# A change to a kernel

A Trainium2 kernel in raw Bass. Each change is traced through the code before it is run; then its result is given, and at the end why.

## The inputs

From the reference program:

~~~python
kernel_name = 'mk_conv_seq_d4_conv_nchw256_r2_b2a622'
~~~

The reference program's inputs, by name, type and shape:

~~~text
x: float32 [4, 128, 32, 32]
L0_conv_Wq: float32 [32, 128]
L0_conv_Wk: float32 [32, 128]
L0_conv_Wv: float32 [32, 128]
L0_conv_Wp: float32 [128, 32]
L1_conv_w1: float32 [32, 128]
L1_conv_bn1_g: float32 [32]
L1_conv_bn1_b: float32 [32]
L1_conv_bn1_m: float32 [32]
L1_conv_bn1_v: float32 [32]
L1_conv_woff: float32 [27, 32, 3, 3]
L1_conv_boff: float32 [27]
L1_conv_w2: float32 [32, 32, 3, 3]
L1_conv_dcn_b: float32 [32]
L1_conv_bn2_g: float32 [32]
L1_conv_bn2_b: float32 [32]
L1_conv_bn2_m: float32 [32]
L1_conv_bn2_v: float32 [32]
L1_conv_w3: float32 [128, 32]
L1_conv_bn3_g: float32 [128]
L1_conv_bn3_b: float32 [128]
L1_conv_bn3_m: float32 [128]
L1_conv_bn3_v: float32 [128]
L2_conv_wq: float32 [16, 128]
L2_conv_bq: float32 [16]
L2_conv_wk: float32 [16, 128]
L2_conv_bk: float32 [16]
L2_conv_wv: float32 [128, 128]
L2_conv_bv: float32 [128]
L2_conv_gamma: float32 [1, 128, 1, 1]
L3_conv_gn_w: float32 [128]
L3_conv_gn_b: float32 [128]
L3_conv_Wq: float32 [128, 128]
L3_conv_bq: float32 [128]
L3_conv_Wk: float32 [128, 128]
L3_conv_bk: float32 [128]
L3_conv_Wv: float32 [128, 128]
L3_conv_bv: float32 [128]
L3_conv_Wp: float32 [128, 128]
L3_conv_bp: float32 [128]
~~~

## The kernel

This version passes the check below. Parts that the changes do not touch are left out, as marked.

~~~python
import numpy as np
import concourse.bass as bass
from concourse import mybir
from contextlib import ExitStack
BATCH, C, H, W = 4, 128, 32, 32
N = H * W
P = 128
TILES = N // P
ROWS = P // W
HALF = 512
R = 32
QK2 = C // 8
TAPS = 9
CORNERS = 4
GROUP = C // 32
EPS = 1e-5
CELLS = H + 1
# ... lines 18 to 21 left out
OFFS = 3 * TAPS
# ... lines 23 to 42 left out
def build(nc, x_dram, weights_dram, out_dram):
# ... lines 44 to 48 left out
    with ctx:
        def sb(name, shape, dt=fp32):
            return ctx.enter_context(nc.sbuf_tensor(name, shape, dt))
        def sem(name):
            return ctx.enter_context(nc.semaphore(name))
        tables = [nc.dram_tensor(f"cell_table{n}", (TABLE, CORNERS * R), fp32).ap() for n in range(2)]
        wts = sb("wts", [P, WIDTH])
        def wt(name, rows=P):
            a, b = AT[name]
            return wts[0:rows, a:b]
# ... lines 59 to 70 left out
        inv = sb("inv", [P, TILES])
        oT = sb("oT", [P, TILES, C])
# ... lines 73 to 76 left out
        bn_s = sb("bn_s", [P, 3])
        bn_t = sb("bn_t", [P, 3])
        cells = sb("cells", [P, CELLS, CELLS])
        tabS = sb("tabS", [P, BATCH, TCHUNKS, P])
        x3s = y = cells[:, :, :].rearrange("p a b -> p (a b)")[:, 0:N]
        offs4 = h2_full = x2_sum = sb("offs4_h2_full_x2_sum", [P, N])
        probsT = sb("probsT", [P, N])
        at = 0
        coordinates = []
        for width in (OFFS, YX, YX, YX, YX, TAPS, TAPS):
            coordinates.append(probsT[:, at:at + TILES * width].rearrange("p (t k) -> p t k", k=width))
            at += TILES * width
        offs, yx, low, frac, rest, mask, mexp = coordinates
# ... lines 90 to 92 left out
        corner_w = sb("corner_w", [P, BATCH, TILES, TAPS * CORNERS])
        got = sb("got", [P, TILES, TAPS, CORNERS * R])
        weighed = sb("weighed", [P, TAPS, CORNERS * R])
# ... lines 96 to 107 left out
        v3T = sb("v3T", [P, TILES, C])
        u3 = sb("u3", [P, C])
        bvp3 = sb("bvp3", [P, C])
# ... lines 111 to 114 left out
        inv3 = sb("inv3", [P, TILES])
        probs = sb("probs", [P, 2, N])
        d4, inv0 = probs[:, 0, :], probs[:, 1, :]
        o3T = h3[:, :].rearrange("p (t c) -> p t c", c=C)
        def pb(name, width):
            return ctx.enter_context(nc.psum_tensor(name, [P, width], fp32))
        xs, xq, ys, yy = pb("xs", N), pb("xq", N), pb("ys", N), pb("yy", N)
        xo, xp = xq[:, 0:HALF], xq[:, HALF:N]
        yo, yt = yy[:, 0:HALF], yy[:, HALF:N]
# ... lines 124 to 130 left out
        x_ready, q_mm, q_high, q_ready, k_mm, k_high, k_ready, v_mm, v_ready = ({
            n: sem(f"{what}_{n}") for n in (0, 2)} for what in (
            "x_ready",
            "q_mm", "q_high", "q_ready",
            "k_mm", "k_high", "k_ready",
            "v_mm", "v_ready"))
        s_mm, max_done, shift_ready, shift_mm, shift_done, t_mm, exp_done, o_mm = ({
            n: sem(f"{what}_{n}") for n in (0, 2)} for what in (
            "s_mm", "max_done",
# ... lines 140 to 146 stand in the diff
        d_mm = sem("d_mm")
        inv0_done = sem("inv0_done")
        inv0_mm = sem("inv0_mm")
        wp_mm = sem("wp_mm")
        x1_ready = sem("x1_ready")
        conv1_mm = sem("conv1_mm")
        cells_done = sem("cells_done")
# ... lines 154 to 159 left out
        corner_ready = sem("corner_ready")
        tab_mm = sem("tab_mm")
        tab_copied = sem("tab_copied")
# ... lines 163 to 193 left out
        inv3_done = sem("inv3_done")
# ... lines 195 to 197 left out
        o3_mm = sem("o3_mm")
        o3_norm = sem("o3_norm")
# ... lines 200 to 205 left out
        def quarter(c, n=1):
            return slice(c * R, (c + n) * R)
        @block.sync
        def _(sp):
# ... lines 210 to 213 left out
            with sp.Fori(0, BATCH // 2) as i:
                for n, table in enumerate(tables):
                    sp.wait_ge(tab_copied, 6 * i + 3 * n + 3)
# ... lines 217 to 233 left out
        def _(pool):
            rows_pair = rows_all[:, :, :].rearrange("p (a n) k -> p a n k", n=2)
            with pool.Fori(0, BATCH // 2) as i:
                for n, table in enumerate(tables):
# ... lines 238 to 242 left out
                    for t in range(TILES):
                        pool.wait_ge(slot_free, 2 * TILES * i + TILES * n + t + 1)
                        pool.sem_inc(pool_go, 1)
                        for k in range(TAPS):
                            at = t * TAPS + k
                            nc.gpsimd.indirect_dma_start(
                                got[:, t, k, :], None, table,
                                bass.IndirectOffsetOnAxis(ap=rows_cur[:, n, at:at + 1], axis=0)).then_inc(got_sem[t], 16)
        @block.tensor
        def _(pe):
# ... lines 253 to 280 left out
            def l0_values_in(i, h):
                for j in range(h * TILES // 2, (h + 1) * TILES // 2):
                    last = nc.tensor.matmul(xo[:, j * R:(j + 1) * R], xcur[:, j * P:(j + 1) * P], wt("wv0"),
# ... lines 284 to 286 left out
            def l0_scores(i, t):
                if t == 0:
                    pe.wait_ge(q_ready[0], i + 1)
# ... lines 290 to 292 left out
                scores(0, i, t, (xs, ys)[t % 2])
# ... lines 294 to 296 left out
            def l0_shifted(i, j):
# ... lines 298 to 302 left out
                shifted_scores(0, i, j, (ys, xs)[j % 2])
            def l0_parts(to, g, v):
                for bank, at in halves(to):
                    for c in range(4):
                        j = g * 4 + c
                        last = nc.tensor.matmul(bank[quarter(c), :], v(j), expT[:, j, at],
                                                start=g == 0, stop=g == TILES // 4 - 1)
                return last
            def l0_denominators(i):
                pe.wait_ge(exp_done[0], TILES * i + TILES - 1)
                l0_parts(ys, 0, lambda j: wt("ones0"))
                pe.wait_ge(exp_done[0], TILES * i + TILES)
                l0_parts(ys, 1, lambda j: wt("ones0")).then_inc(d4_mm, 1)
            def l0_values(i):
                l0_parts(xs, 0, lambda j: vT[:, j, C - R:C])
                l0_parts(xs, 1, lambda j: vT[:, j, C - R:C]).then_inc(o_mm[0], 1)
            def l0_end(i, samples_too):
                pe.wait_ge(d4_copied, i + 1)
                for t in range(TILES):
                    last = nc.tensor.matmul(ys[:, t:t + 1], d4[:, t * P:(t + 1) * P], wt("dsum"), start=True, stop=True)
                last.then_inc(d_mm, 1)
                if samples_too:
                    l1_turn(0, 3, xo)
# ... lines 326 to 328 left out
                for t in range(TILES):
                    last = nc.tensor.matmul(ys[:, t * P:(t + 1) * P], inv[:, t:t + 1].to_broadcast([P, P]), ident,
                                            start=True, stop=True)
                last.then_inc(inv0_mm, 1)
            def l1_conv1(i, h):
                nc.tensor.matmul((yt, yo)[h][:, :], wt("w1"),
                                 xall[:, bass.ds(i, 1), h * HALF:(h + 1) * HALF].rearrange("p b n -> p (b n)"),
                                 start=True, stop=True).then_inc(conv1_mm, 1)
            def l1_offsets(i, h):
                pe.wait_ge(cells_done, 2 * CORNERS * i + 2 * CORNERS)
                for n, (a, b) in enumerate(PLACES):
                    last = nc.tensor.matmul((yt, yo)[h][quarter(n), :], wt("woff")[:, quarter(n)],
# ... lines 341 to 355 stand in the diff
                        rows = P if k < TCHUNKS - 1 else TLAST
                        last = nc.tensor.transpose(bank[0:rows, (k - a) * P:(k - a + 1) * P],
                                                   flat[:, k * P:k * P + rows], ident)
                    last.then_inc(tab_mm, 1)
            def l1_turn(i, t, bank):
                pe.wait_ge(sample_ready, TILES * i + t + 1)
                if t:
                    pe.wait_ge(st_copied, TILES * i + t)
                for g in range(TURNS):
                    last = nc.tensor.transpose(bank[0:TR, g * P:(g + 1) * P], samples[:, t % 2, g * TR:(g + 1) * TR], ident)
                last.then_inc(st_mm, 1)
            def l1_conv2(i, h):
                pe.wait_ge(st_copied, TILES * i + (TILES // 2) * (h + 1))
                bank, at = halves(ys)[h]
                for g in range(TURNS):
                    last = nc.tensor.matmul(bank, wt("w2", TR)[:, g * P:(g + 1) * P], samplesT[:, g, at],
                                            start=g == 0, stop=g == TURNS - 1)
                if h:
                    last.then_inc(w2_mm, 1)
            def l1_conv3(i):
                pe.wait_ge(h2_split, i + 1)
                project(ys, w3_stack[:, :], h2_stack, w3_mm)
            def l2_q(i):
                pe.wait_ge(x_ready[2], i + 1)
                project(ys, wt("wq2"), x2, q_mm[2])
            def l2_k(i):
                project(xq, wt("wk2"), x2, k_mm[2])
            def l2_v(i):
                for j in range(TILES):
                    last = nc.tensor.matmul(xs[:, j * C:(j + 1) * C], x2[:, j * P:(j + 1) * P], wt("wv2"),
                                            start=True, stop=True)
                last.then_inc(v_mm[2], 1)
            def l2_scores(i, t):
                if t == 0:
                    pe.wait_ge(q_ready[2], i + 1)
# ... lines 391 to 399 left out
                shifted_scores(2, i, j, (xs, xq)[j % 2])
            def l2_values(i, t):
# ... lines 402 to 412 stand in the diff
                pe.wait_ge(mom_ready, i + 1)
                nc.tensor.matmul(yo[:, 0:2], wt("gavg"), mom[:, :], start=True, stop=True).then_inc(g_mm, 1)
# ... lines 415 to 417 left out
            def l3_k(i):
                project(ys, wt("wk3"), h3, k3_mm)
            def l3_values_in(i):
                pe.wait_ge(q3_ready, i + 1)
                for j in range(TILES):
                    last = nc.tensor.matmul(yy[:, j * C:(j + 1) * C], h3[:, j * P:(j + 1) * P], u3[:, :],
                                            start=True, stop=True)
                last.then_inc(v3_mm, 1)
            def l3_scores(i, t, pair):
                if t == 0:
                    pe.wait_ge(k3_ready, i + 1)
                for to, at in halves(pair):
                    last = nc.tensor.matmul(to, q3[:, t * P:(t + 1) * P], k3[:, at], start=True, stop=True)
                last.then_inc(s3_mm, 1)
            def l3_turn(i, t, h, bank):
                if h and bank is yt:
# ... lines 434 to 438 left out
                for j in range(TILES // 2):
                    at = (h * TILES // 2 + j) * P
                    last = nc.tensor.transpose(bank[:, j * P:(j + 1) * P], probs[:, t % 2, at:at + P], ident)
                last.then_inc(pt_mm, 1)
            def l3_values(i, t):
                pe.wait_ge(pt_act, TILES * i + t + 1)
                pe.wait_ge(pt_dve, TILES * i + t + 1)
                if t:
                    pe.wait_ge(o3_norm, TILES * i + t)
                for j in range(TILES):
                    last = nc.tensor.matmul(yo[:, 0:C], probsT[:, j * P:(j + 1) * P], v3T[:, j, :],
                                            start=j == 0, stop=j == TILES - 1)
                last.then_inc(o3_mm, 1)
            def l3_end(i):
                pe.wait_ge(o3_norm, TILES * i + TILES)
# ... lines 454 to 460 stand in the diff
                for t in range(TILES):
                    l0_scores(a, t)
                    if t in (3, 4):
                        l0_values_in(a, t - 3)
                    if b is not None and t in (1, 2):
                        l1_conv1(b, t - 1)
                    if b is not None and t == 6:
                        l1_offsets(b, 0)
                if b is not None:
                    l1_offsets(b, 1)
                l0_shift(a)
# ... lines 472 to 480 stand in the diff
                l0_denominators(a)
                if samples_too:
                    l1_turn(0, 1, xo)
                l0_values(a)
                if samples_too:
                    l1_turn(0, 2, xo)
                l0_end(a, samples_too)
                if b is not None:
                    pe.wait_ge(tab_copied, 3 * b + 3)
                if following is not None:
                    l0_project(following)
            def second_loop_step(a, b, c):
                L3, L2, SAMPLES = a is not None, b is not None, c is not None
                score_banks = (ys, ys) if L2 else (ys, xs)
                turn_banks = (yt, yt) if L2 else (yt, xp)
                if L2:
                    l2_q(b)
# ... lines 498 to 503 stand in the diff
                    l3_project(a)
                    if L2:
                        pe.wait_ge(q_ready[2], b + 1)
                    l3_k(a)
                    l3_values_in(a)
                if L2:
                    l2_scores(b, 0)
                if L3:
                    l3_scores(a, 0, ys)
                if L2:
# ... lines 514 to 519 stand in the diff
                        l3_turn(a, t, 0, turn_banks[0])
                    if L2 and t == 3:
                        shift_rows(2, b, xq)
                    if L3 and L2 and t + 1 < TILES:
                        l3_scores(a, t + 1, ys)
                    if L3 and not L2 and t + 2 < TILES:
                        l3_scores(a, t + 2, score_banks[t % 2])
                    if SAMPLES and t > 3:
                        if L3:
                            pe.wait_ge(o3_norm, TILES * a + t)
                        l1_turn(c, t - 4, yo)
                    if L3:
# ... lines 532 to 537 stand in the diff
                                l2_shifted(b, n - 6)
                            else:
                                l2_values(b, n - 14)
                    if SAMPLES and t > 3:
                        pe.wait_ge(st_copied, TILES * c + t - 3)
                    if L3:
                        l3_values(a, t)
                if SAMPLES:
                    l1_turn(c, 4, yt)
                    l1_turn(c, 5, yt)
                if L3:
                    l3_end(a)
                if L2:
                    for n in range(2, TILES):
                        l2_values(b, n)
                        if SAMPLES and n == 2:
                            l1_turn(c, 6, yt)
                            if L3:
                                pe.wait_ge(y_ready, a + 2)
                            l1_conv2(c, 0)
                        if SAMPLES and n == 3:
                            l1_turn(c, 7, yt)
                        if SAMPLES and n == 4:
                            l1_conv2(c, 1)
                        if SAMPLES and n == 6:
# ... lines 563 to 565 left out
            l0_project(0)
            first_loop_step(0, None, 1)
            pe.wait_ge(weights_in, 16)
# ... lines 569 to 592 stand in the diff
            second_loop_step(BATCH - 2, BATCH - 1, None)
            second_loop_step(BATCH - 1, None, None)
        @block.scalar
        def _(act):
            def copy(to, bank):
                return nc.scalar.activation(to, bank, ACT.Copy)
# ... lines 599 to 601 left out
            def shift_copy(L, i, bank):
                act.wait_ge(shift_mm[L], i + 1)
                copy(q_stack[quarter(3), :], bank[quarter(3), :]).then_inc(shift_done[L], 1)
            def l0_project(i):
                act.wait_ge(q_mm[0], i + 1)
                nc.scalar.activation(q_stack[0:3 * R, :], xq[0:3 * R, :], ACT.Copy, scale=float(R) ** -0.5)\
# ... lines 608 to 610 left out
            def l0_values_in(i):
                act.wait_ge(v_mm[0], i + 1)
                copy(vT[:, :, C - R:C], xo[:, 0:TILES * R].rearrange("p (j r) -> p j r", r=R)).then_inc(v_ready[0], 1)
            def l0_end(i):
                act.wait_ge(o_mm[0], i + 1)
# ... lines 616 to 630 stand in the diff
                                     bias=wt("boff")).then_inc(off4_copied, 1)
# ... lines 632 to 639 stand in the diff
                    copy(to, bank[0:rows, 0:(b - a) * P].rearrange("p (k d) -> p k d", d=P)).then_inc(tab_copied, 1)
            def l1_turn(i, t, bank):
                act.wait_ge(st_mm, TILES * i + t + 1)
                copy(samplesT[:, :, t * P:(t + 1) * P],
                     bank[0:TR, 0:TURNS * P].rearrange("p (g n) -> p g n", g=TURNS)).then_inc(st_copied, 1)
            def l1_conv2(i):
                act.wait_ge(w2_mm, i + 1)
                for to in (h2_full, h2_stack):
                    nc.scalar.activation(to[:, :], ys[:, :], ACT.Relu, bias=bn_t[:, 1:2], scale=bn_s[:, 1:2])\
                        .then_inc(h2_high, 1)
            def l1_end(i):
                act.wait_ge(x2_added, i + 1)
                nc.scalar.activation(x2[:, :], x2_sum[:, :], ACT.Relu, bias=bn_t[:, 2:3]).then_inc(x_ready[2], 1)
            def l1_keep(i):
                copy(xall[:, bass.ds(i, 1), :].rearrange("p b n -> p (b n)"), x2[:, :]).then_inc(x2_copied, 1)
            def l2_q(i):
                act.wait_ge(q_mm[2], i + 1)
                nc.scalar.activation(q_stack[0:3 * R, :], ys[0:3 * R, :], ACT.Identity, bias=wt("bq2")[0:3 * R, :])\
                    .then_inc(q_high[2], 1)
            def l2_k(i):
# ... lines 660 to 665 stand in the diff
            def l3_norm(i):
                act.wait_ge(gaff_ready, i + 1)
                nc.scalar.activation(h3[:, :], x3[:, :], ACT.Identity, bias=gbias[:, :], scale=gscale[:, :])\
                    .then_inc(h3_ready, 1)
            def l3_residual(i):
                act.wait_ge(y_out, 16 * i + 16)
                nc.scalar.activation(x3s[:, :], x3[:, :], ACT.Identity, bias=bp3s[:, :], scale=2.0 ** -0.5)\
                    .then_inc(h3_ready, 1)
            def l3_q(i):
                act.wait_ge(q3_mm, i + 1)
                nc.scalar.activation(q3[:, :], yy[:, :], ACT.Identity, bias=bq3s[:, :], scale=float(C) ** -0.5)\
                    .then_inc(q3_ready, 1)
            def l3_k(i):
                act.wait_ge(k3_mm, i + 1)
                nc.scalar.activation(k3[:, :], ys[:, :], ACT.Identity, bias=wt("bk3")).then_inc(k3_ready, 1)
            def l3_exp(i, t, pair):
                act.wait_ge(max3_done, TILES * i + t + 1)
                if t >= 2:
                    act.wait_ge(pt_mm, 2 * TILES * i + 2 * (t - 1))
                nc.scalar.activation(probs[:, t % 2, :], pair[:, :], ACT.Exp, bias=neg_max3[:, t:t + 1],
                                     accum_out=denom3[:, t:t + 1]).then_inc(exp3_done, 1)
# ... lines 687 to 695 stand in the diff
                shift_copy(0, a, xs)
                if b is not None:
                    l1_offsets(b, 1)
                for j in range(TILES):
                    exponentials(0, a, j, (ys, xs)[j % 2])
# ... lines 701 to 707 stand in the diff
                if following is not None:
                    l0_next(following)
                l0_end(a)
                if samples_too:
                    l1_turn(0, 2, xo)
                    l1_turn(0, 3, xo)
                if following is not None:
                    l0_project(following)
            def second_loop_step(a, b, c):
# ... lines 717 to 722 stand in the diff
                    l2_k(b)
                if L3:
# ... lines 725 to 727 left out
                if L2:
                    l1_keep(b)
                if L3:
# ... lines 731 to 736 stand in the diff
                        l1_turn(c, t - 4, yo)
                    if L3:
                        l3_turn(a, t, yt if L2 else xp)
                    if L2 and 3 <= t < 7:
                        exponentials(2, b, 2 * t - 6, xs)
                    if L3 and t + 1 < TILES:
# ... lines 743 to 752 stand in the diff
            act.wait_ge(weights0_in, 16)
            l0_project(0)
# ... lines 755 to 759 left out
            for b in range(2, BATCH):
                act.wait_ge(x_in[b], 16)
# ... lines 762 to 780 stand in the diff
                second_loop_step(i, i + 1, i + 2)
            second_loop_step(BATCH - 2, BATCH - 1, None)
            second_loop_step(BATCH - 1, None, None)
        @block.vector
        def _(dve):
            def low_part(stack, c, bank, n, before, high, done, op=ALU.add):
                dve.wait_ge(high, n)
                nc.vector.scalar_tensor_tensor(stack[quarter(c), :], bank[quarter(c), :], before,
                                               stack[quarter(c), :].bitcast(fp32), op, ALU.subtract).then_inc(done, 1)
# ... lines 790 to 793 left out
            def shift_parts(L, i):
                dve.drain()
                nc.vector.tensor_copy(shift[:, :, 0:1], neg_max[:, :].rearrange("p (t a) -> p t a", a=1))
                dve.drain()
                nc.vector.tensor_tensor(shift[:, :, 1:2], neg_max[:, :].rearrange("p (t a) -> p t a", a=1),
                                        shift[:, :, 0:1], ALU.subtract).then_inc(shift_ready[L], 1)
            def l0_project(i):
                low_part(q_stack, 2, xq, i + 1, float(R) ** -0.5, q_high[0], q_ready[0], ALU.mult)
                low_part(k_stack, 1, yy, i + 1, 0.0, k_high[0], k_ready[0])
            def l0_denominators(i, samples_too):
                dve.wait_ge(d4_mm, i + 1)
                nc.vector.tensor_copy(d4, ys[:, :]).then_inc(d4_copied, 1)
                if samples_too:
                    l1_samples(0, 3)
                dve.wait_ge(d_mm, i + 1)
                nc.vector.reciprocal(inv[:, :], ys[:, 0:TILES]).then_inc(inv0_done, 1)
                if samples_too:
                    l1_samples(0, 4)
            def l0_end(i):
                dve.wait_ge(inv0_mm, i + 1)
                nc.vector.tensor_copy(inv0, ys[:, :])
                dve.drain()
                dve.wait_ge(wp_mm, i + 1)
                nc.vector.tensor_tensor(inv0, xs[:, :], inv0, ALU.mult)
# ... lines 818 to 826 stand in the diff
                                        wt("base").rearrange("p (t k) -> p t k", k=YX), ALU.add)
                dve.drain()
                nc.vector.tensor_scalar(yx[:, :, :], yx[:, :, :], -1.0, float(H), ALU.max, ALU.min)
                dve.drain()
                nc.vector.tensor_scalar(low[:, :, :], yx[:, :, :], 0.5, ROUND, ALU.add, ALU.add)
                dve.drain()
                nc.vector.tensor_scalar(low[:, :, :], low[:, :, :], ROUND, None, ALU.subtract)
                dve.drain()
                nc.vector.scalar_tensor_tensor(rows_all[:, bass.ds(i, 1), :].rearrange("p b (t k) -> p (b t) k", k=TAPS),
                                               low[:, :, 0:TAPS], float(CELLS), low[:, :, TAPS:YX],
                                               ALU.mult, ALU.add).then_inc(rows_ready, 1)
                nc.vector.scalar_tensor_tensor(frac[:, :, :], yx[:, :, :], 1.0, low[:, :, :], ALU.add, ALU.subtract)
                dve.drain()
                nc.vector.tensor_scalar(rest[:, :, :], frac[:, :, :], -1.0, 1.0, ALU.mult, ALU.add)
                dve.wait_ge(mask_exp, i + 1)
                nc.vector.tensor_scalar(mask[:, :, :], mexp[:, :, :], 1.0, None, ALU.add)
                dve.drain()
                nc.vector.reciprocal(mask[:, :, :], mask[:, :, :])
                dve.drain()
                for dy, part in enumerate((rest, frac)):
                    nc.vector.tensor_tensor(wy[:, dy, :, :], part[:, :, 0:TAPS], mask[:, :, :], ALU.mult)
                dve.drain()
                for c in range(CORNERS):
                    part = (rest, frac)[c % 2]
                    to = corner_w[:, bass.ds(i, 1), :, :].rearrange("p b t (k c) -> p (b t k) c", c=CORNERS)[:, :, c]
                    last = nc.vector.tensor_tensor(to.rearrange("p (t k) -> p t k", k=TAPS), wy[:, c // 2, :, :],
                                                   part[:, :, TAPS:YX], ALU.mult)
                last.then_inc(corner_ready, 1)
            def l1_weigh(i, t):
                dve.wait_ge(got_sem[t], 16 * TAPS * (i + 1))
                w = corner_w[:, bass.ds(i, 1), t, :].rearrange("p b k -> p (b k)")
                nc.vector.tensor_tensor(weighed[:, :, :].rearrange("p k (c r) -> p (k c) r", r=R),
                                        got[:, t, :, :].rearrange("p k (c r) -> p (k c) r", r=R),
                                        w.rearrange("p (k a) -> p k a", a=1).to_broadcast([P, TAPS * CORNERS, R]),
                                        ALU.mult).then_inc(slot_free, 1)
                dve.drain()
                if t == TILES - 1:
                    dve.sem_inc(table_free, 1)
            def l1_add(i, t):
# ... lines 866 to 870 left out
                dve.drain()
            def l1_samples(i, t):
                l1_weigh(i, t)
                l1_add(i, t)
            def l1_conv2(i):
                dve.wait_ge(h2_high, 2 * i + 2)
                nc.vector.tensor_tensor(h2_stack[quarter(2, 2), :], h2_full[quarter(2, 2), :],
                                        h2_stack[quarter(2, 2), :].bitcast(fp32), ALU.subtract).then_inc(h2_split, 1)
            def l1_end(i):
                dve.wait_ge(w3_mm, i + 1)
                nc.vector.scalar_tensor_tensor(x2_sum[:, :], ys[:, :], bn_s[:, 2:3],
                                               xall[:, bass.ds(i, 1), :].rearrange("p b n -> p (b n)"),
                                               ALU.mult, ALU.add).then_inc(x2_added, 1)
            def l2_v(i):
                dve.wait_ge(v_mm[2], i + 1)
                nc.vector.tensor_tensor(vT[:, :, 0:C], xs[:, :].rearrange("p (j c) -> p j c", c=C),
                                        wt("bv2").rearrange("p (a c) -> p a c", a=1).to_broadcast([P, TILES, C]),
                                        ALU.add).then_inc(v_ready[2], 1)
# ... lines 889 to 897 stand in the diff
                nc.vector.scalar_tensor_tensor(x3[:, :], xs[:, :], wt("gamma"),
                                               xall[:, bass.ds(i, 1), :].rearrange("p b n -> p (b n)"), ALU.mult,
                                               ALU.add).then_inc(x3_ready, 1)
            def l3_moments(i):
                dve.drain()
                for h in range(2):
                    nc.vector.bn_stats(stats[:, h, :], x3[:, h * HALF:(h + 1) * HALF])
                dve.drain()
                nc.vector.bn_aggr(mom[:, :], stats[:, :, :].rearrange("p h s -> p (h s)"))
                dve.drain()
                nc.vector.scalar_tensor_tensor(mom[:, 1:2], mom[:, 0:1], mom[:, 0:1], mom[:, 1:2], ALU.mult,
                                               ALU.add).then_inc(mom_ready, 1)
            def l3_norm(i):
                dve.wait_ge(g_mm, i + 1)
                nc.vector.tensor_copy(gmom[:, :], yo[:, 0:2])
                dve.drain()
                nc.vector.tensor_scalar(gsq[:, :], gmom[:, 0:1], gmom[:, 0:1], EPS, ALU.mult, ALU.subtract)
                dve.drain()
                nc.vector.tensor_tensor(gvar[:, :], gmom[:, 1:2], gsq[:, :], ALU.subtract).then_inc(gvar_ready, 1)
                dve.wait_ge(gstd_ready, i + 1)
                nc.vector.reciprocal(gscale[:, :], gstd[:, :])
                dve.drain()
                nc.vector.tensor_tensor(gscale[:, :], gscale[:, :], wt("gn_w"), ALU.mult)
                dve.drain()
                nc.vector.tensor_tensor(gbias[:, :], gmom[:, 0:1], gscale[:, :], ALU.mult)
                dve.drain()
                nc.vector.tensor_tensor(gbias[:, :], wt("gn_b"), gbias[:, :], ALU.subtract).then_inc(gaff_ready, 1)
            def l3_values_in(i):
                dve.wait_ge(v3_mm, i + 1)
                nc.vector.tensor_tensor(v3T[:, :, :], yy[:, :].rearrange("p (j c) -> p j c", c=C),
                                        bvp3[:, :].rearrange("p (a c) -> p a c", a=1).to_broadcast([P, TILES, C]),
# ... lines 929 to 933 left out
            def l3_turn(i, t):
                dve.wait_ge(pt_mm, 2 * TILES * i + 2 * t + 1)
                nc.vector.tensor_copy(probsT[:, 0:HALF], yt[:, :]).then_inc(pt_dve, 1)
# ... lines 937 to 946 stand in the diff
                nc.vector.scalar_tensor_tensor(y[:, :], ys[:, :], 2.0 ** -0.5, x3s[:, :], ALU.mult,
                                               ALU.add).then_inc(y_ready, 1)
            def first_loop_step(a, b, following, samples_too=False):
                for t in range(TILES):
# ... lines 951 to 957 stand in the diff
                l0_denominators(a, samples_too)
                l0_end(a)
                if following is not None:
                    l0_project(following)
            def second_loop_step(a, b, c):
                L3, L2, SAMPLES = a is not None, b is not None, c is not None
                if L3:
                    l3_moments(a)
                    l3_norm(a)
                if L2:
                    low_part(q_stack, 2, ys, b + 1, wt("bq2")[quarter(2), :], q_high[2], q_ready[2])
                    low_part(k_stack, 1, xq, b + 1, wt("bk2")[quarter(1), :], k_high[2], k_ready[2])
                    l2_v(b)
                if L3:
                    l3_values_in(a)
                if L2:
                    maximum(2, b, 0, xq)
                if L3:
                    l3_max(a, 0, ys)
                if L2:
                    maximum(2, b, 1, xs)
                for t in range(TILES):
                    if L3:
                        l3_turn(a, t)
                    if SAMPLES and t >= 3:
                        l1_weigh(c, t - 3)
                    if L3:
# ... lines 985 to 1004 stand in the diff
                    if SAMPLES:
                        l1_samples(c, 6)
                    for n in range(2, TILES):
                        l2_values(b, n)
                        if SAMPLES and n == 2:
                            l1_samples(c, 7)
                        if SAMPLES and n == 4:
                            l1_conv2(c)
                        if SAMPLES and n == 6:
                            l1_end(c)
                    l2_end(b)
            nc.vector.memset(cells[:, :, :], 0.0)
            nc.vector.memset(shift[:, :, :], 0.0)
            nc.vector.memset(vT[:, :, C:C + 1], 1.0)
# ... lines 1019 to 1024 left out
            nc.vector.tensor_copy(k_stack[quarter(3), :], wt("ones")[quarter(3), :].to_broadcast([R, N]))
# ... lines 1026 to 1032 left out
            nc.vector.tensor_scalar(bq3s[:, :], wt("bq3"), float(C) ** -0.5, None, ALU.mult)
            nc.vector.tensor_scalar(bp3s[:, :], wt("bp3"), 2.0 ** -0.5, None, ALU.mult)
            dve.drain()
            for c in (1, 3):
                nc.vector.tensor_tensor(w3_stack[quarter(c), :], wt("w3")[quarter(c), :],
                                        w3_stack[quarter(c), :].bitcast(fp32), ALU.subtract)
            dve.wait_ge(setup_sqrt, 1)
            nc.vector.reciprocal(bn_s[:, :], bn_std[:, :])
            dve.drain()
            nc.vector.tensor_tensor(bn_s[:, :], bn_s[:, :], wt("bn_g"), ALU.mult)
            dve.drain()
            nc.vector.tensor_tensor(bn_t[:, :], wt("bn_m"), bn_s[:, :], ALU.mult)
            dve.drain()
            nc.vector.tensor_tensor(bn_t[:, :], wt("bn_b"), bn_t[:, :], ALU.subtract)
            dve.drain()
            nc.vector.scalar_tensor_tensor(bn_t[:, 1:2], bn_s[:, 1:2], wt("dcn_b"), bn_t[:, 1:2], ALU.mult,
# ... lines 1049 to 1051 left out
            with dve.Fori(0, BATCH - 2) as i:
                first_loop_step(i + 1, i, i + 2)
            dve.wait_ge(corner_ready, 1)
# ... lines 1055 to 1062 stand in the diff
            with dve.Fori(0, BATCH - 2) as i:
                second_loop_step(i, i + 1, i + 2)
            second_loop_step(BATCH - 2, BATCH - 1, None)
            second_loop_step(BATCH - 1, None, None)
def pack(a):
# ... lines 1068 to 1084 left out
    for n, (name, k) in enumerate((("bn_g", "g"), ("bn_b", "b"), ("bn_m", "m"), ("bn_v", "v"))):
# ... lines 1086 to 1088 left out
    order = [2 * k for k in range(TAPS)] + [2 * k + 1 for k in range(TAPS)] + list(range(YX, OFFS))
    woff = a["L1_conv_woff"][order]
    to = np.zeros((CORNERS, R, 4, R), np.float32)
    for n, (oy, ox) in enumerate(PLACES):
        for c in range(CORNERS):
            ky, kx = oy + c // 2, ox + c % 2
            if (oy == 0 or ky == 2) and (ox == 0 or kx == 2):
                to[c, :, n, :OFFS] = woff[:, :, ky, kx].T
    put("woff", to.reshape(P, -1))
    put("boff", column(a["L1_conv_boff"][order]))
    put("osum", np.concatenate([np.eye(R, OFFS)] * 4, axis=0))
    p, t, k = np.arange(P)[:, None, None], np.arange(TILES)[None, :, None], np.arange(TAPS)[None, None, :]
    by, bx = t * ROWS + p // W - 1 + k // 3, p % W - 1 + k % 3 + 0 * t
# ... lines 1102 to 1111 left out
    put("bv2", np.broadcast_to(a["L2_conv_bv"], (P, C)))
# ... lines 1113 to 1119 left out
    put("bv3", np.broadcast_to(column(a["L3_conv_bv"]), (C, P)))
# ... lines 1121 to 1137 left out
~~~

## The check

Each version is built for the chip and then run in the instruction-level simulator with its race detector on. The run must end, and the outputs must be finite and agree with the reference within bounds. A version can fail by a data race, a semaphore race, a deadlock, NaN or inf, wrong values, a read of memory that it has not written, or a refusal by the build. The simulator fills memory that was never written with NaN and refuses most reads of bytes that still belong to an earlier tile. The race detector takes semaphore waits and drains, with what follows from them, as order. Queue order serves between TensorE's matmuls and transposes, except in the row-tile case below; on another engine it does not order a compute instruction's write after an earlier compute instruction's read, whatever the distance. It also counts as data races, when nothing orders them, two engines on one PSUM bank and 32-partition quadrant, reads included; two matmuls from different row tiles of one tiling mode into one bank and quadrant; and two Pool instructions in which different Q7 cores both read or both write the same 16 partitions, the cores being counted from each operand's start partition. A wait on an engine's compute instruction covers its earlier compute instructions. Most reads of SBUF or PSUM bytes last written under another tensor's name are refused, padding included.

## Change 1, to the kernel above

~~~diff
--- before.py
+++ after.py
@@ -140,7 +140,9 @@
             "shift_ready", "shift_mm", "shift_done",
             "t_mm", "exp_done",
             "o_mm"))
+        inv2_done = sem("inv2_done")
         o_norm = sem("o_norm")
+        o_last = sem("o_last")
         ot_mm = sem("ot_mm")
         d4_mm, d4_copied = sem("d4_mm"), sem("d4_copied")
         o4_copied = sem("o4_copied")
@@ -341,15 +343,15 @@
                                             cells[:, h * H // 2 + a:(h + 1) * H // 2 + a, b:b + W],
                                             start=True, stop=True)
                 last.then_inc(off4_mm, 1)
-            def l1_offsets_turn(i):
+            def l1_offsets_turn(i, bank):
                 pe.wait_ge(off4_copied, 2 * i + 2)
                 for t in range(TILES):
-                    last = nc.tensor.matmul(xp[:, t * OFFS:(t + 1) * OFFS], offs4[:, t * P:(t + 1) * P], wt("osum"),
+                    last = nc.tensor.matmul(bank[:, t * OFFS:(t + 1) * OFFS], offs4[:, t * P:(t + 1) * P], wt("osum"),
                                             start=True, stop=True)
                 last.then_inc(off_mm, 1)
-            def l1_table(i):
+            def l1_table(i, third):
                 flat = cells[:, :, :].rearrange("p a b -> p (a b)")
-                for n, (bank, a, b) in enumerate(TABLE_BANKS):
+                for n, (bank, a, b) in enumerate(((yt, 0, 4), (yo, 4, 8), (third, 8, 9))):
                     if n == 2:
                         pe.wait_ge(off_read, i + 1)
                     for k in range(a, b):
@@ -402,11 +404,14 @@
                 if t == 0:
                     pe.wait_ge(exp_done[2], TILES * i + TILES)
                 if t >= 2:
-                    pe.wait_ge(o_norm, TILES * i + t - 1)
+                    pe.wait_ge(o_norm, (TILES - 1) * i + t - 1)
                 weigh_values(2, t, (xo, xp)[t % 2][:, 0:C + 1], C)
             def l2_end(i):
                 for t in range(TILES):
-                    pe.wait_ge(o_norm, TILES * i + t + 1)
+                    if t < TILES - 1:
+                        pe.wait_ge(o_norm, (TILES - 1) * i + t + 1)
+                    else:
+                        pe.wait_ge(o_last, i + 1)
                     last = nc.tensor.transpose(xs[:, t * P:(t + 1) * P], oT[:, t, :], ident)
                 last.then_inc(ot_mm, 1)
             def l3_groups(i):
@@ -454,7 +459,6 @@
                 for t in range(TILES):
                     last = nc.tensor.transpose(ys[:, t * P:(t + 1) * P], o3T[:, t, :], ident)
                 last.then_inc(ot3_mm, 1)
-            TABLE_BANKS = ((yt, 0, 4), (yo, 4, 8), (xp, 8, 9))
             def first_loop_step(a, b, following, samples_too=False):
                 if b is not None:
                     pe.wait_ge(x1_ready, b + 1)
@@ -472,9 +476,9 @@
                 for j in range(TILES):
                     l0_shifted(a, j)
                     if b is not None and j == 1:
-                        l1_offsets_turn(b)
+                        l1_offsets_turn(b, xp)
                     if b is not None and j == 4:
-                        l1_table(b)
+                        l1_table(b, xp)
                 pe.wait_ge(v_ready[0], a + 1)
                 if samples_too:
                     l1_turn(0, 0, xo)
@@ -498,6 +502,9 @@
                     l2_k(b)
                 if L3:
                     l3_groups(a)
+                if L2 and not L3:
+                    pe.wait_ge(q_ready[2], b + 1)
+                    l1_offsets_turn(BATCH - 1, ys)
                 if L2:
                     l2_v(b)
                 if L3:
@@ -514,6 +521,8 @@
                     pe.wait_ge(v_ready[2], b + 1)
                     l2_scores(b, 1)
                 for t in range(TILES):
+                    if L2 and not L3 and t == 3:
+                        pe.wait_ge(tab_copied, 3 * BATCH)
                     if L3:
                         if not L2 and t == 0:
                             l3_scores(a, 1, xs)
@@ -532,6 +541,8 @@
                         l3_turn(a, t, 1, turn_banks[1])
                     if L2:
                         for n in (2 * t, 2 * t + 1):
+                            if not L3 and n == 4:
+                                l1_table(BATCH - 1, ys)
                             if t < 3:
                                 l2_scores(b, n + 2)
                             elif t < 7:
@@ -569,24 +580,21 @@
             with pe.Fori(0, BATCH - 2) as i:
                 first_loop_step(i + 1, i, i + 2)
             first_loop_step(BATCH - 1, BATCH - 2, None, samples_too=True)
+            l1_turn(0, 4, xo)
             pe.wait_ge(x1_ready, BATCH)
+            l1_conv1(BATCH - 1, 0)
             nc.tensor.matmul(ys[:, 0:C], wt("wvT3"), wt("wp3"), start=True, stop=True)
             nc.tensor.matmul(ys[:, C:2 * C], wt("bv3"), wt("wp3"), start=True, stop=True).then_inc(setup_pe, 1)
-            for h in range(2):
-                l1_conv1(BATCH - 1, h)
-            l1_turn(0, 4, xo)
             l1_turn(0, 5, xo)
-            for h in range(2):
-                l1_offsets(BATCH - 1, h)
+            l1_conv1(BATCH - 1, 1)
             l1_turn(0, 6, xo)
             pe.wait_ge(setup_act, 2)
             l1_conv2(0, 0)
             l1_turn(0, 7, xo)
-            l1_offsets_turn(BATCH - 1)
             l1_conv2(0, 1)
-            l1_table(BATCH - 1)
+            for h in range(2):
+                l1_offsets(BATCH - 1, h)
             l1_conv3(0)
-            pe.wait_ge(tab_copied, 3 * BATCH)
             second_loop_step(None, 0, 1)
             with pe.Fori(0, BATCH - 2) as i:
                 second_loop_step(i, i + 1, i + 2)
@@ -616,15 +624,14 @@
                 copy(o4, xs[:, :]).then_inc(o4_copied, 1)
             def l0_next(i):
                 copy(xcur[:, :], xall[:, bass.ds(i, 1), :].rearrange("p b n -> p (b n)")).then_inc(x_ready[0], 1)
-            def l1_cells(i):
-                for h, bank in enumerate((yt, yo)):
-                    act.wait_ge(conv1_mm, 2 * i + h + 1)
-                    for c in range(CORNERS):
-                        dy, dx = c // 2, c % 2
-                        at = slice(1 - dy + h * H // 2, 1 - dy + (h + 1) * H // 2)
-                        nc.scalar.activation(cells[quarter(c), at, 1 - dx:1 - dx + W],
-                                             bank[quarter(c), :].rearrange("p (a b) -> p a b", b=W), ACT.Relu,
-                                             bias=bn_t[quarter(c), 0:1], scale=bn_s[quarter(c), 0:1]).then_inc(cells_done, 1)
+            def l1_cells(i, h):
+                act.wait_ge(conv1_mm, 2 * i + h + 1)
+                for c in range(CORNERS):
+                    dy, dx = c // 2, c % 2
+                    at = slice(1 - dy + h * H // 2, 1 - dy + (h + 1) * H // 2)
+                    nc.scalar.activation(cells[quarter(c), at, 1 - dx:1 - dx + W],
+                                         (yt, yo)[h][quarter(c), :].rearrange("p (a b) -> p a b", b=W), ACT.Relu,
+                                         bias=bn_t[quarter(c), 0:1], scale=bn_s[quarter(c), 0:1]).then_inc(cells_done, 1)
             def l1_offsets(i, h):
                 act.wait_ge(off4_mm, 2 * i + h + 1)
                 nc.scalar.activation(offs4[:, h * HALF:(h + 1) * HALF], (yt, yo)[h][:, :], ACT.Identity,
@@ -632,8 +639,8 @@
             def l1_mask(i):
                 act.wait_ge(off_read, i + 1)
                 nc.scalar.activation(mexp[:, :, :], offs[:, :, YX:OFFS], ACT.Exp, scale=-1.0).then_inc(mask_exp, 1)
-            def l1_table(i):
-                for n, (bank, a, b) in enumerate(((yt, 0, 4), (yo, 4, 8), (xp, 8, 9))):
+            def l1_table(i, third):
+                for n, (bank, a, b) in enumerate(((yt, 0, 4), (yo, 4, 8), (third, 8, 9))):
                     rows = P if n < 2 else TLAST
                     act.wait_ge(tab_mm, 3 * i + n + 1)
                     to = tabS[0:rows, bass.ds(i, 1), a:b, :].rearrange("p i k d -> p (i k) d")
@@ -660,6 +667,10 @@
                 act.wait_ge(k_mm[2], i + 1)
                 nc.scalar.activation(k_stack[0:3 * R, :], xq[0:3 * R, :], ACT.Identity, bias=wt("bk2")[0:3 * R, :])\
                     .then_inc(k_high[2], 1)
+            def l2_values(i, t):
+                act.wait_ge(inv2_done, TILES * i + t + 1)
+                nc.scalar.activation(oT[:, t, :], (xo, xp)[t % 2][:, 0:C], ACT.Copy, scale=inv[:, t:t + 1])\
+                    .then_inc(o_norm, 1)
             def l3_deviation(i):
                 act.wait_ge(gvar_ready, i + 1)
                 nc.scalar.activation(gstd[:, :], gvar[:, :], ACT.Sqrt).then_inc(gstd_ready, 1)
@@ -687,9 +698,14 @@
             def l3_turn(i, t, bank):
                 act.wait_ge(pt_mm, 2 * TILES * i + 2 * t + 2)
                 copy(probsT[:, HALF:N], bank[:, :]).then_inc(pt_act, 1)
+            def l3_values(i, t):
+                act.wait_ge(o3_mm, TILES * i + t + 1)
+                act.wait_ge(inv3_done, TILES * i + t + 1)
+                nc.scalar.activation(o3T[:, t, :], yo[:, 0:C], ACT.Copy, scale=inv3[:, t:t + 1]).then_inc(o3_norm, 1)
             def first_loop_step(a, b, following, samples_too=False):
                 if b is not None:
-                    l1_cells(b)
+                    for h in range(2):
+                        l1_cells(b, h)
                 l0_values_in(a)
                 if b is not None:
                     l1_offsets(b, 0)
@@ -701,7 +717,7 @@
                     if b is not None and j == 3:
                         l1_mask(b)
                     if b is not None and j == 5:
-                        l1_table(b)
+                        l1_table(b, xp)
                 if samples_too:
                     l1_turn(0, 0, xo)
                     l1_turn(0, 1, xo)
@@ -717,6 +733,9 @@
                 L3, L2, SAMPLES = a is not None, b is not None, c is not None
                 if L2:
                     l2_q(b)
+                if L2 and not L3:
+                    for h in range(2):
+                        l1_offsets(BATCH - 1, h)
                 if L3:
                     l3_deviation(a)
                 if L2:
@@ -731,6 +750,12 @@
                     l3_residual(a)
                     l3_exp(a, 0, ys)
                 for t in range(TILES):
+                    if L3 and t:
+                        l3_values(a, t - 1)
+                    if L2 and not L3 and t == 1:
+                        l1_mask(BATCH - 1)
+                    if L2 and not L3 and t == 2:
+                        l1_table(BATCH - 1, ys)
                     if L2 and t == 3:
                         shift_copy(2, b, xq)
                     if SAMPLES and t > 3:
@@ -743,10 +768,23 @@
                         l3_exp(a, t + 1, (ys if L2 else (ys, xs)[(t + 1) % 2]))
                     if L2 and 3 <= t < 7:
                         exponentials(2, b, 2 * t - 5, xq)
+                if L2:
+                    l2_values(b, 0)
+                    l2_values(b, 1)
+                if L3:
+                    l3_values(a, TILES - 1)
                 if SAMPLES:
-                    for t in range(4, TILES):
-                        l1_turn(c, t, yt)
-                    l1_conv2(c)
+                    l1_turn(c, 4, yt)
+                    l1_turn(c, 5, yt)
+                if L2:
+                    for n in range(2, TILES):
+                        if n < TILES - 1:
+                            l2_values(b, n)
+                        if SAMPLES and n in (2, 3):
+                            l1_turn(c, n + 4, yt)
+                        if SAMPLES and n == 4:
+                            l1_conv2(c)
+                if SAMPLES:
                     l1_end(c)
             act.dma_start(xall[:, 0, :], x_view[0]).then_inc(x_in[0], 16)
             act.dma_start(wts[:, FIRST:WIDTH], weights_dram[:, FIRST:WIDTH]).then_inc(weights_in, 16)
@@ -762,19 +800,16 @@
             with act.Fori(0, BATCH - 2) as i:
                 first_loop_step(i + 1, i, i + 2)
             first_loop_step(BATCH - 1, BATCH - 2, None, samples_too=True)
+            l1_turn(0, 4, xo)
+            l1_cells(BATCH - 1, 0)
             act.wait_ge(setup_pe, 1)
             for n, to in enumerate((u3, bvp3)):
                 copy(to[:, :], ys[:, n * C:(n + 1) * C]).then_inc(setup_act, 1)
-            l1_cells(BATCH - 1)
-            l1_turn(0, 4, xo)
             l1_turn(0, 5, xo)
-            for h in range(2):
-                l1_offsets(BATCH - 1, h)
             l1_turn(0, 6, xo)
+            l1_cells(BATCH - 1, 1)
             l1_turn(0, 7, xo)
-            l1_mask(BATCH - 1)
             l1_conv2(0)
-            l1_table(BATCH - 1)
             l1_end(0)
             second_loop_step(None, 0, 1)
             with act.Fori(0, BATCH - 2) as i:
@@ -818,9 +853,9 @@
                 dve.drain()
                 x = xall[:, bass.ds(i, 1), :].rearrange("p b n -> p (b n)")
                 nc.vector.tensor_tensor(x, inv0, x, ALU.add).then_inc(x1_ready, 1)
-            def l1_coordinates(i):
+            def l1_coordinates(i, bank):
                 dve.wait_ge(off_mm, i + 1)
-                nc.vector.tensor_copy(offs[:, :, :], xp[:, 0:TILES * OFFS].rearrange("p (t k) -> p t k", k=OFFS))\
+                nc.vector.tensor_copy(offs[:, :, :], bank[:, 0:TILES * OFFS].rearrange("p (t k) -> p t k", k=OFFS))\
                     .then_inc(off_read, 1)
                 dve.drain()
                 nc.vector.tensor_tensor(yx[:, :, :], offs[:, :, 0:YX],
@@ -889,9 +924,11 @@
             def l2_values(i, t):
                 dve.wait_ge(o_mm[2], TILES * i + t + 1)
                 bank = (xo, xp)[t % 2]
-                nc.vector.reciprocal(inv[:, t:t + 1], bank[:, C:C + 1])
-                dve.drain()
-                nc.vector.tensor_scalar(oT[:, t, :], bank[:, 0:C], inv[:, t:t + 1], None, ALU.mult).then_inc(o_norm, 1)
+                nc.vector.reciprocal(inv[:, t:t + 1], bank[:, C:C + 1]).then_inc(inv2_done, 1)
+                if t == TILES - 1:
+                    dve.drain()
+                    nc.vector.tensor_scalar(oT[:, t, :], bank[:, 0:C], inv[:, t:t + 1], None, ALU.mult)\
+                        .then_inc(o_last, 1)
             def l2_end(i):
                 dve.wait_ge(ot_mm, i + 1)
                 dve.wait_ge(x2_copied, i + 1)
@@ -937,10 +974,6 @@
             def l3_inverse(i, t):
                 dve.wait_ge(exp3_done, TILES * i + t + 1)
                 nc.vector.reciprocal(inv3[:, t:t + 1], denom3[:, t:t + 1]).then_inc(inv3_done, 1)
-            def l3_values(i, t):
-                dve.wait_ge(o3_mm, TILES * i + t + 1)
-                dve.wait_ge(inv3_done, TILES * i + t + 1)
-                nc.vector.tensor_scalar(o3T[:, t, :], yo[:, 0:C], inv3[:, t:t + 1], None, ALU.mult).then_inc(o3_norm, 1)
             def l3_end(i):
                 dve.wait_ge(ot3_mm, i + 1)
                 dve.wait_ge(h3_ready, 2 * i + 2)
@@ -951,7 +984,7 @@
                     maximum(0, a, t, (xs, ys)[t % 2])
                 shift_parts(0, a)
                 if b is not None:
-                    l1_coordinates(b)
+                    l1_coordinates(b, xp)
                 if samples_too:
                     for t in range(3):
                         l1_samples(0, t)
@@ -985,20 +1018,20 @@
                         if t + 1 < TILES:
                             l3_max(a, t + 1, (ys if L2 else (ys, xs)[(t + 1) % 2]))
                         l3_inverse(a, t)
+                    if L2 and not L3 and t == 0:
+                        l1_coordinates(BATCH - 1, ys)
                     if L2 and t < 3:
                         maximum(2, b, 2 * t + 2, xq)
                         maximum(2, b, 2 * t + 3, xs)
                     if SAMPLES and t >= 3:
                         l1_add(c, t - 3)
-                    if L3:
-                        l3_values(a, t)
                     if L2 and t == 2:
                         shift_parts(2, b)
-                    if SAMPLES and t == 7:
-                        l1_samples(c, 5)
-                if L2:
-                    l2_values(b, 0)
-                    l2_values(b, 1)
+                    if L2 and t == 7:
+                        l2_values(b, 0)
+                        l2_values(b, 1)
+                if SAMPLES:
+                    l1_samples(c, 5)
                 if L3:
                     l3_end(a)
                 if L2:
@@ -1055,8 +1088,6 @@
             first_loop_step(BATCH - 1, BATCH - 2, None, samples_too=True)
             for t in range(5, TILES):
                 l1_samples(0, t)
-            l1_coordinates(BATCH - 1)
-            dve.wait_ge(corner_ready, BATCH)
             l1_conv2(0)
             l1_end(0)
             second_loop_step(None, 0, 1)
~~~

### Trace

1. Hunks in order.
- Semaphores `inv2_done` and `o_last` are added.
- `l1_offsets_turn` and `l1_table` take a bank; `TABLE_BANKS` goes.
- PE `l2_values` and `l2_end` count `o_norm` in sevens, with `o_last` for tile 7.
- PE `second_loop_step(None, 0, 1)` gains the offset turn of image 3, in `ys`, its table, with the third part in `ys`, and a `tab_copied` wait at t == 3.
- The PE middle part is reordered: `conv1` halves are split and offsets come late.
- ACT: `l1_cells(i, h)`, new `l2_values` and `l3_values`, and image 3's offsets, mask and table moved.
- DVE: `l1_coordinates` takes a bank, `l2_values` keeps reciprocals plus tile 7, `l3_values` goes, `l1_samples(c, 5)` moves, and `wait_ge(corner_ready, BATCH)` goes.

2. `o_norm` counts. ACT runs tiles 0 and 1, then n = 2..6, so 7 increments per image. PE tile t waits for `7*i + t - 1`: tile 2 of image 0 needs 1 (tile 0 normalised, same bank `xo`), tile 7 needs 6 (tile 5, same bank `xp`), and tile 7 of image 3 needs 27. `l2_end` needs 7i+7 at t = 6 and `o_last` i+1 at t = 7. The counts agree.

3. Are `inv` and the banks shared safely between DVE and ACT? DVE's `reciprocal(...).then_inc(inv2_done, 1)` fires 8 times an image, and ACT waits for `TILES * i + t + 1`, so DVE has left the bank when ACT reads it. For tile 7 DVE drains between the reciprocal and `tensor_scalar`. ACT's tile 6 reads `xo` meanwhile, and tile 7 is in `xp`, another bank. The next image's writes of `inv` and `oT` follow `o_mm[2]`, which PE issues after `l2_end` waited for `o_norm` and `o_last`; that covers the old reads by ACT, DVE and PE.

4. Operands. ACT reads PSUM and writes SBUF with a [P,1] scale. The Trainium skill's ScalarE page allows scale as a per-partition pointer operand. `ACT.Copy` with a float scale and `Identity` with a pointer scale already stand in the kernel. The page names special Copy operand handling without forbidding a pointer scale, so a small doubt about the builder remains.

5. `l3_values` on ACT. It waits for `o3_mm` and `inv3_done`, reads `yo` and writes `o3T`, which is `h3`. PE's earlier `h3` reads are covered by `o3_mm`. Order at trip t: PE ends trip t-1 with `l3_values(a, t-1)`, needing `pt_act` and `pt_dve`, and ACT gave `pt_act` inside trip t-1. ACT then normalises at the head of trip t, before `l1_turn(c, t-4, yo)`. PE waits for `o3_norm` 8a+t before that turn writes `yo`, so there is no cycle and no bank clash. At t = 3 ACT's tile 2 precedes `shift_copy`, and PE's `l3_values(a, 2)` precedes `shift_rows`. Tile 7 comes after the loop, before PE's `l3_end` wait for 8a+8.

6. The DVE waits on `o3_mm` are gone: what ordered DVE's `probsT[:, 0:HALF]` write behind PE's read? DVE's `l3_turn` waits for `pt_mm` 16i+2t+1, a transpose PE issues after `l3_values` of t-1, and a wait covers earlier instructions. `inv3` is rewritten only after the next image's `exp3_done`, behind ACT's last read.

7. The tail of a middle step (0, 1, 2), for a cycle.
- DVE: at t = 7 `l1_add(c, 4)`, then reciprocals 0 and 1, then sample 5, `l3_end`, sample 6, n = 2...
- PE: n = 14 and 15 give values 0 and 1, `l3_values(7)`, turns 4 and 5, `l3_end`, value 2, turn 6, `conv2` half 0, value 3, turn 7, value 4, `conv2` half 1.
- ACT: values 0 and 1, `l3_values(7)`, turns 4 and 5, value 2, turn 6, value 3, turn 7, value 4, `conv2`, values 5 and 6, `l1_end`.

PE value 6 needs `o_norm` +5, which is ACT's value 4, before `conv2`. PE value 7 needs +6, which is ACT's value 5, before ACT's `l1_end` wait. DVE's `l1_end(c)` at n = 6 needs `w3_mm`; line 563 on is left out, but `l1_conv3` can only follow `h2_split`, which DVE gives at n = 4. Nothing closes into a cycle.

8. The middle section. PE: turn 4, conv1 half 0, setup matmuls, turn 5, conv1 half 1, turn 6, wait `setup_act` 2, conv2 half 0, turn 7, conv2 half 1, offsets, conv3. ACT: turn 4, cells half 0, setup copies, turn 5, turn 6, cells half 1, turn 7, conv2. Turn 7 needs `st_copied` 7, which ACT gives before cells half 1, and conv1 half 1 is already issued. `l1_offsets(3, h)` waits for `cells_done` 32, so `yt` and `yo` have been read before they are overwritten. Conv1 half 0 into `yt` follows PE's `tab_copied` 9 wait.

9. `offs4` is also `h2_full` and `x2_sum`; does the late `l1_offsets` overwrite live data? ACT writes it after `l2_q(0)`, whose wait on `q_mm[2]` follows PE's `x_ready[2]` wait. That is raised by ACT's `l1_end`, the last `x2_sum` reader. DVE's `h2_full` read and `x2_sum` write come earlier in the same chain. The next writer, `l1_conv2(1)`, waits for `w2_mm`, issued after PE's offset turn. This alias is safe.

10. `ys` in step (None, 0, 1). `l2_q` is read by ACT, then by DVE's `low_part`; PE waits for `q_ready[2]` 1 before the offset turn. The turn needs `off4_copied` 8; ACT gives it right after `l2_q`, from `off4_mm` 7 and 8 already issued. The output is 8*27 = 216 columns, inside one bank. DVE's `l1_coordinates` waits for `off_mm` 4 and raises `off_read` 4. PE's third table part waits for that before writing `ys`. ACT's copies raise `tab_copied` to 12, and PE waits for 12 at t == 3, before any turn into `yo` at t > 3 and before conv2 into `ys`.

11. A cycle there? DVE's coordinates at t = 0 wait for `mask_exp` 4; ACT's mask at t = 1 needs only `off_read`. ACT's work before it, `l2_k` and `l1_keep`, needs nothing from those coordinates. PE scores 4 and 5 need maxima 2 and 3, which DVE reaches after the mask. PE's table at n = 4 follows, and ACT takes it at t = 2 before `shift_copy`. Progress holds.

12. `probsT` and `cells` reuse. The coordinates occupy 936 of 1024 columns of `probsT`. The next step's `l3_turn` writes on ACT follow `pt_mm`, `exp3_done` and `max3_done`, a later DVE instruction, so the coordinate reads have ended. `x3s` lies on `cells`; ACT writes it after having waited for `tab_mm` 12, so the transposes have read. The storage of `wy` is left out of the print.

13. Removed `corner_ready` wait. `corner_w[3]` is next read by `l1_weigh(3, t)`, a step later, with many DVE drains between. Image 2's weights are likewise behind drains.

14. Weighing up: no fault is found in the printed lines. The riskiest new access is the write of `offs4` over `x2_sum`, closed by `act.wait_ge(q_mm[2], i + 1)` in `l2_q`. The residual doubt lies in unseen lines and the Copy scale. The forecast is a pass.

Verdict before the run: it passes the check (chance of passing: 86 in 100).

### Result

The version passed the check.

## Why change 1 passed

A near version failed with a semaphore race:

~~~text
SemaphoreRace: DVE (I-3683) increments semaphore 145:o_norm from 7 to 8 and is not ordered after PE (I-1468)'s wait for it >= 7, which can be met by Activation (I-2844) (incremented it to 7) and also by this update: on hardware the wait may pass after either.
~~~

From that version to this one:

~~~diff
--- before.py
+++ after.py
@@ -143,4 +143,5 @@
         inv2_done = sem("inv2_done")
         o_norm = sem("o_norm")
+        o_last = sem("o_last")
         ot_mm = sem("ot_mm")
         d4_mm, d4_copied = sem("d4_mm"), sem("d4_copied")
@@ -404,9 +405,12 @@
                     pe.wait_ge(exp_done[2], TILES * i + TILES)
                 if t >= 2:
-                    pe.wait_ge(o_norm, TILES * i + t - 1)
+                    pe.wait_ge(o_norm, (TILES - 1) * i + t - 1)
                 weigh_values(2, t, (xo, xp)[t % 2][:, 0:C + 1], C)
             def l2_end(i):
                 for t in range(TILES):
-                    pe.wait_ge(o_norm, TILES * i + t + 1)
+                    if t < TILES - 1:
+                        pe.wait_ge(o_norm, (TILES - 1) * i + t + 1)
+                    else:
+                        pe.wait_ge(o_last, i + 1)
                     last = nc.tensor.transpose(xs[:, t * P:(t + 1) * P], oT[:, t, :], ident)
                 last.then_inc(ot_mm, 1)
@@ -925,5 +929,5 @@
                     dve.drain()
                     nc.vector.tensor_scalar(oT[:, t, :], bank[:, 0:C], inv[:, t:t + 1], None, ALU.mult)\
-                        .then_inc(o_norm, 1)
+                        .then_inc(o_last, 1)
             def l2_end(i):
                 dve.wait_ge(ot_mm, i + 1)
~~~

The place most easily broken is the split of `l2_values` over two engines. Tiles 0 to 6 are normalised on Activation, `scale=inv[:, t:t + 1])` with `.then_inc(o_norm, 1)`, while tile 7 stays on DVE. In the near version DVE's tile 7 also raised `o_norm`, and PE waited for `TILES * i + t + 1`. DVE orders its tile 7 behind `o_mm[2]`, which PE gives after a wait that reaches only Activation's tile 5, and behind its own reciprocal and drain, but not behind Activation's tile 6, so either engine's increment could bring the count to 7. The message states exactly this: the wait for >= 7 can be met by Activation's increment or by DVE's, after which the transpose of tile 6 may read `oT[:, 6, :]` too early.

Here DVE ends with `.then_inc(o_last, 1)`, so each semaphore has one incrementing engine. PE counts `(TILES - 1) * i + t + 1` up to tile 6 and then `pe.wait_ge(o_last, i + 1)`. For image 0 that is 1 to 7 and then 1; for image 3 it is 22 to 28 and then 4. The bank wait `(TILES - 1) * i + t - 1` gives 6 for tile 7 of image 0, which is Activation's tile 5 in the same bank `xp`. The deciding rule, one wait that different increments, not ordered behind one another or behind the wait, can meet, comes from the message and the check.

On a chip. No chip run of this version is shown, and a pass in the simulator leaves that open.

The trace in hindsight. Step 2 decided it with correct counts: 7 increments an image, 6 for tile 7 of image 0, 27 for tile 7 of image 3. It checked that the counts agree, but did not say that the semaphore shared as in the near version would race; the single incrementing engine is what removes that race here. Step 3 closed the sharing of `inv` and the banks. A detail in step 13 is false: `corner_w[3]` is written in step (None, 0, 1) and read by `l1_weigh(3, t)` in step (1, 2, 3), two steps later and not one, which only puts more drains between. Steps 7 and 12 rested partly on left-out lines (`l1_conv3`'s place, the storage of `wy`). Step 13 closed the removed `corner_ready` wait by drains between. The pass settles for the checker the doubt in step 4 about `ACT.Copy` with a pointer scale, and the unseen lines.

To carry over. When a change splits the work behind one counting semaphore between two engines, check that each increment a wait does not count is ordered after that wait or after the increments it counts; where the increments are on compute instructions, as here, a semaphore per engine, with each wait's multiplier recounted, keeps it sound.
